# A change to a kernel

A Trainium2 kernel in raw Bass. Each change is traced through the code before it is run; then its result is given, and at the end why.

## The inputs

From the reference program:

~~~python
kernel_name = 'mk_gnn_resnorm_d2_gnn_r64_2f5480'
~~~

The reference program's inputs, by name, type and shape:

~~~text
x: float32 [50000, 128]
src: int32 [12500]
dst: int32 [12500]
edge_attr_128: float32 [12500, 128]
edge_type_8: int32 [12500]
L0_gnn_W_node: float32 [128, 128]
L0_gnn_b_node: float32 [128]
L0_gnn_W_edge: float32 [128, 128]
L0_gnn_b_edge: float32 [128]
L0_gnn_W_msg: float32 [128, 128]
L0_gnn_b_msg: float32 [128]
L1_gnn_W: float32 [2, 8, 128, 128]
L1_gnn_att_q: float32 [2, 128, 1]
L1_gnn_att_k: float32 [2, 128, 1]
L1_gnn_bias: float32 [2, 128]
~~~

## The kernel

This version passes the check below. Parts that the changes do not touch are left out, as marked.

~~~python
from contextlib import ExitStack
import concourse.bass as bass
from concourse import mybir
ALU = mybir.AluOpType
ACT = mybir.ActivationFunctionType
AX = mybir.AxisListType
F32 = mybir.dt.float32
BF16 = mybir.dt.bfloat16
I32 = mybir.dt.int32
U8 = mybir.dt.uint8
P = 128
EPS = 1e-5
SLOPE = 0.2
BIG = 1.0e30
SKIP = 1.0e6
G = 7
class Tally:
    def __init__(self, eng, sem):
        self.eng, self.sem, self.n = eng, sem, 0
    def of(self, ins):
        ins.then_inc(self.sem, 1)
        self.n += 1
        return ins
    def wait(self, n=None):
        self.eng.wait_ge(self.sem, self.n if n is None else n)
    def step(self, ins):
        self.of(ins)
        self.wait()
def graph_layers(nc, x, src, dst, ea, typ, w_node, b_node, w_edge, b_edge, w_msg, b_msg, w_rel, att_q,
                 att_k, bias, out):
    N, D = x.shape
    E = src.shape[0]
    R = w_rel.shape[1]
    TL = -(-E // P)
    NG = TL // G
    EP = P * TL
    QF, LAST = E // P, E % P
    GD = G * D
    HALVES = ((0, 512), (512, GD))
    SL = TL
    FULL, REST = E // SL, E % SL
    assert D == P and TL % G == 0 and NG % 2 == 0 and QF == TL - 1 and 0 < LAST < P
    assert FULL == P - 1 and 0 < REST < SL
    BR = 10
    BC = N // P // BR
    BREM = N - BC * BR * P
    assert BREM <= P and (N // P) % BR == 0
    SLOTS = 3
    K_A = 3
    K_H = [K_A + NG, K_A + NG + 2 + 10]
    K_M = [K_H[0] + 2, K_H[1] + 3]
    K_E = [K_M[0] + 10, BC + 1]
    HA = (7, 5)
    N0 = [(h + 1) * (R - 1) + 2 for h in HA]
    PIECES = 7
    N1 = [n + 2 * (PIECES - 1) + 8 for n in N0]
    N_S = [{N1[j] + s * (NG * (R - 1) - 1 - N1[j]) // HA[j]: s for s in range(HA[j])} for j in range(2)]
    CARRIES = ("turn", "turn", "max", None, "sum", "whole")
    W = 2 * BR + 2 * G
    XD, XS = 2 * BR, 2 * BR + G
    assert K_E[0] == K_H[1] and 0 < K_E[1] - K_M[1] < NG
    x1_table = nc.dram_tensor("x1_table", (EP, D), F32).ap()
    h1_table = nc.dram_tensor("h1_table", (EP, D), F32).ap()
    typ_rows = nc.dram_tensor("typ_rows", (TL, P), U8).ap()
    same_rows = nc.dram_tensor("same_rows", (TL, P), U8).ap()
    alpha_rows = nc.dram_tensor("alpha_rows", (TL, P), F32).ap()
    with ExitStack() as ctx:
        def sb(name, shape, dt=F32):
            return ctx.enter_context(nc.sbuf_tensor(name, shape, dt))
        def sem(name):
            return ctx.enter_context(nc.semaphore(name))
        xs = sb("xs", [P, TL, D])
        ys = sb("ys", [P, TL, D])
        xd = sb("xd", [P, TL, D])
        work = sb("work", [P, 2, GD])
        stage = sb("stage", [P, SLOTS * BR * D])
        opT = sb("opT", [P, 2, GD])
        typB = sb("typB", [P, 2, GD], U8)
        sameB = sb("sameB", [P, 2, GD], U8)
        wr = sb("wr", [P, R, D])
        q8c = sb("q8c", [P, TL, R])
        q8r = sb("q8r", [TL, R, P])
        mixed = sb("mixed", [P, 2, P])
        identS = sb("identS", [P, P + 2])
        carryF = sb("carryF", [TL, TL])
        carryB = sb("carryB", [TL, TL])
        relu_row = sb("relu_row", [P, 2, P])
        turn = sb("turn", [P, P + 1])
        far = sb("far", [1, TL])
        kpad = sb("kpad", [P, 2 * TL - 1])
        wqk = sb("wqk", [P, 2, R])
        qk = sb("qk", [P, 2, 2])
        k1col = sb("k1col", [P, 1])
        bcol = sb("bcol", [P, 8])
        first = sb("first", [P, 1])
        tail = sb("tail", [P, 1])
        skip = sb("skip", [P, 2])
        keep = sb("keep", [TL, 2])
        epsc = sb("epsc", [P, 1])
        srcI = sb("srcI", [P, TL], I32)
        dstG = sb("dstG", [P, TL], I32)
        outI = sb("outI", [P, TL], I32)
        posI = sb("posI", [P, TL], I32)
        src1 = sb("src1", [P, TL])
        rcpC = sb("rcpC", [P, TL])
        same, nxt, pre, suf, gate, rcp, qR, t0, keyed = (sb("r_" + n, [TL, P]) for n in
                                                          ("same", "next", "pre", "suf", "gate", "rcp", "q", "t0", "keyed"))
        lg_a, fm_a, mx_a = (sb("r_" + n, [P, P]) for n in ("lg", "fm", "m"))
        colbf = sb("colbf", [P, 2, SL + 1], BF16)
        st = sb("st", [P, 2, W, 6])
        sm = sb("sm", [P, 2, W, 2])
        df = sb("df", [P, 2, W])
        rs = sb("rs", [P, 2, W])
        nm = sb("nm", [P, 2, W])
        ps_y = ctx.enter_context(nc.psum_tensor("ps_y", [P, 2, 1024], F32))
        ps_t = ctx.enter_context(nc.psum_tensor("ps_t", [P, 1024], F32))
        ps_k = ctx.enter_context(nc.psum_tensor("ps_k", [P, 512], F32))
        ps_s = ctx.enter_context(nc.psum_tensor("ps_s", [P, 512], F32))
        ident = identS[:, 1:P + 1]
        sd = df
        m_node, m_edge = mixed[:, 0, :], mixed[:, 1, :]
        hot = mixed[0:TL].rearrange("p a b -> p (a b)").bitcast(U8).rearrange("p (r e) -> p r e", e=P)
        lg, fm, mx = (a[0:TL, :] for a in (lg_a, fm_a, mx_a))
        lgC, fmC, mxC = (a[:, 0:TL] for a in (lg_a, fm_a, mx_a))
        S0 = 6 * G
        def scr(n, width=1):
            return xd[:, S0 + n:S0 + n + width, :].rearrange("p a b -> p (a b)")
        srcR, typR, dstR, prevR, nextR = (scr(n)[0:TL, :].bitcast(I32) for n in range(5))
        dstS, aboveS, diffS, lowS = (scr(5 + n)[:, 0:SL].bitcast(I32) for n in range(4))
        srcF, dstF, outF = (scr(9 + n)[0:TL, :] for n in range(3))
        w_sm = scr(12, 3).rearrange("p (a b) -> p a b", a=3)
        w_mT = scr(15)
        diags = scr(16, 2)[0:TL, 0:2 * TL]
        spread = scr(18, 2)[0:TL, :]
        typ8, same8 = (scr(21 + n)[0:TL, 0:P // 4].bitcast(U8) for n in range(2))
        ones = scr(55)
        wT = xd[:, S0 + 23:S0 + 23 + 2 * R, :]
        w_all = xd[:, S0 + 23 + 2 * R:S0 + 23 + 4 * R, :]
        srcB = work[:, 0, :].bitcast(I32)
        stepT = work[:, 1, 0:GD // 2].bitcast(BF16)
        hits = work[:, 1, GD // 2:GD // 2 + G * SL // 2].bitcast(BF16).rearrange("p (t c) -> p t c", c=SL)
        def slot(c):
            b = c % SLOTS
            return stage[:, b * BR * D:(b + 1) * BR * D].rearrange("p (r d) -> p r d", d=D)
        def grp(t, g):
            return t[:, g * G:g * G + G, :]
        def cols_of(t, g):
            return grp(t, g).rearrange("p a b -> p (a b)")
        def grpc(t, g):
            return t[:, g * G:g * G + G]
        def home(n):
            g = n // (R - 1)
            return n % 2 if g == 0 else n % 3 if n % 3 < 2 else 1 + g
        def masked(n):
            return work[:, home(n), :] if home(n) < 2 else cols_of(xs, home(n) - 2)
        def earlier_use(n):
            return max((m for m in range(n) if home(m) == home(n)), default=None)
        def back(t):
            return ps_s[:, t * P:(t + 1) * P] if t < 4 else ps_k[:, (t - 4) * P:(t - 3) * P]
        def wide(ap, n):
            return ap.unsqueeze(2).to_broadcast([ap.shape[0], ap.shape[1], n])
        def mid(ap, n):
            return ap.unsqueeze(1).to_broadcast([ap.shape[0], n, ap.shape[1]])
        src_in = sem("src_in"); idx_in = sem("idx_in"); par_in = sem("par_in"); w0_in = sem("w0_in"); w1_in = sem("w1_in")
        ea_in = [sem(f"ea_in{c}") for c in range(NG // 2)]
        flags_out = sem("flags_out"); srcB_in = sem("srcB_in")
        typB_in = [sem(f"typB_in{u}") for u in range(2)]
        sameB_in = [sem(f"sameB_in{u}") for u in range(2)]
        bulk_in = [sem(f"bulk_in{b}") for b in range(SLOTS)]
        bulk_out = [sem(f"bulk_out{b}") for b in range(SLOTS)]
        xs_in = [[sem(f"xs_in{j}{u}") for u in range(2)] for j in range(3)]
        xd_in = [sem(f"xd_in{u}") for u in range(2)]
        tab_out = [[sem(f"tab_out{j}{u}") for u in range(2)] for j in range(2)]
        rows_out = sem("rows_out")
        skips = sem("skips"); consts = sem("consts"); fills = sem("fills")
        src_f = sem("src_f"); src_T = sem("src_T"); src_r = sem("src_r"); flags_f = sem("flags_f")
        dst_f = sem("dst_f"); dst_T = sem("dst_T"); dst_r = sem("dst_r")
        diag_r = sem("diag_r"); diag_p = sem("diag_p"); deg_r = sem("deg_r"); deg_T = sem("deg_T")
        wmT_p = sem("wmT_p"); wmT_s = sem("wmT_s"); wrT_p = sem("wrT_p"); wrT_s = sem("wrT_s")
        bsum_r = sem("bsum_r"); mix_p = sem("mix_p"); mix_s = sem("mix_s"); c_r = sem("c_r")
        wqk_p = sem("wqk_p"); wqk_s = sem("wqk_s"); prol_d = sem("prol_d"); k_r = sem("k_r")
        pro = sem("dve_steps")
        b_sum = sem("b_sum"); b_sd = sem("b_sd"); b_rs = sem("b_rs"); b_norm1 = sem("b_norm1"); b_norm2 = sem("b_norm2")
        p_step = sem("p_step"); p_row = sem("p_row"); p_ready = sem("p_ready")
        a_T = sem("a_T"); a_Ts = sem("a_Ts"); a_msg = sem("a_msg"); a_ys = sem("a_ys"); a_scan = sem("a_scan")
        a_norm = sem("a_norm")
        x_T = sem("x_T"); x_used = sem("x_used")
        f_sum = sem("f_sum"); f_sd = sem("f_sd"); f_rs = sem("f_rs")
        f_rows = [sem(f"f_rows{j}") for j in range(3)]
        f_q = [sem(f"f_q{j}") for j in range(2)]; f_qs = [sem(f"f_qs{j}") for j in range(2)]
        q_T = sem("q_T"); q_used = sem("q_used")
        cy_in = sem("cy_in"); cy_ps = sem("cy_ps")
        w_diff = sem("w_diff")
        m_T = [sem(f"m_T{j}") for j in range(2)]; m_Ts = [sem(f"m_Ts{j}") for j in range(2)]
        m_mask = [sem(f"m_mask{j}") for j in range(2)]; m_used = [sem(f"m_used{j}") for j in range(2)]
        m_ys = [sem(f"m_ys{j}") for j in range(2)]; m_k = [sem(f"m_k{j}") for j in range(2)]
        s_arg = [sem(f"s_arg{j}") for j in range(2)]; s_exp = [sem(f"s_exp{j}") for j in range(2)]
        s_alpha = [sem(f"s_alpha{j}") for j in range(2)]
        k_read = [sem(f"k_read{j}") for j in range(2)]
        al_out = sem("al_out"); al_in = [sem(f"al_in{i}") for i in range(NG - min(HA))]
        g_mul = [sem(f"g_mul{j}") for j in range(2)]
        g_scan = [sem(f"g_scan{j}") for j in range(2)]; g_act = [sem(f"g_act{j}") for j in range(2)]
        g_T = [sem(f"g_T{j}") for j in range(2)]; last_used = sem("last_used")
        refill = sem("refill")
        x_bulk = x[0:BC * BR * P].rearrange("(p r) d -> p r d", p=P)
        o_bulk = out[0:BC * BR * P].rearrange("(p r) d -> p r d", p=P)
        x1_rows = x1_table.rearrange("(t p) d -> p t d", p=P)
        h1_rows = h1_table.rearrange("(t p) d -> p t d", p=P)
        src_pad = src.unsqueeze(0)
        typ_flat = typ_rows.rearrange("t p -> (t p)").unsqueeze(0)
        same_flat = same_rows.rearrange("t p -> (t p)").unsqueeze(0)
        alpha_flat = alpha_rows.rearrange("t p -> (t p)").unsqueeze(0)
        def part(j, s):
            return int(s >= HA[j])
        def alpha_at(j, s):
            i = s - HA[j] * part(j, s)
            earlier = [(jj, ss) for jj in range(2) for ss in range(NG)
                       if ss - HA[jj] * part(jj, ss) == i and (jj, ss) <= (j, s)]
            return al_in[i], 16 * len(earlier)
        Q16 = QF // 16 * 16
        BLOCKS = ((0, Q16), (Q16, QF))
        WHOLE = ((0, 112), (112, FULL))
        N_IDX = 4 + 3 + 3 + 3 + 3 + 2
        N_PAR = 15
        block = ctx.enter_context(nc.Block())
        @block.sync
        def _(sp):
            def load_rows(dest, v, s):
                for lo, hi in BLOCKS:
                    sp.dma_start(dest[lo:hi, :], v[lo * P:hi * P].rearrange("(t p) -> t p", p=P)).then_inc(s, 16)
                sp.dma_start(dest[QF:TL, 0:LAST], v[QF * P:E].unsqueeze(0)).then_inc(s, 16)
            def src_spread(g):
                if (g + 1) * GD <= E:
                    sp.dma_start(srcB, src_pad[:, g * GD:(g + 1) * GD].to_broadcast([P, GD])).then_inc(srcB_in, 16)
                    return
                real = E - g * GD
                sp.dma_start(srcB[:, 0:real], src_pad[:, g * GD:E].to_broadcast([P, real])).then_inc(srcB_in, 16)
                sp.dma_start(srcB[:, real:GD], src_pad[:, 0:GD - real].to_broadcast([P, GD - real])).then_inc(srcB_in, 16)
            def same_spread(n):
                g = n % NG
                sp.dma_start(sameB[:, n % 2, :], same_flat[:, g * GD:(g + 1) * GD].to_broadcast([P, GD])).then_inc(sameB_in[n % 2], 16)
            def typ_spread(n):
                g = n % NG
                sp.dma_start(typB[:, n % 2, :], typ_flat[:, g * GD:(g + 1) * GD].to_broadcast([P, GD])).then_inc(typB_in[n % 2], 16)
            def edges(c):
                t0_, t1_ = 2 * c * G, min(2 * (c + 1) * G, QF)
                sp.dma_start(ys[:, t0_:t1_, :], ea[t0_ * P:t1_ * P].rearrange("(t p) d -> p t d", p=P)).then_inc(ea_in[c], 16)
                if t1_ == QF:
                    sp.dma_start(ys[0:LAST, QF, :], ea[QF * P:E]).then_inc(ea_in[c], 16)
                    sp.dma_start(ys[LAST:P, QF, :], ea[0:P - LAST]).then_inc(ea_in[c], 16)
            def bulk_step(k):
                b = (k - 1) % SLOTS
                sp.wait_ge(b_norm2, k)
                sp.dma_start(o_bulk[:, (k - 1) * BR:k * BR, :], slot(b)).then_inc(bulk_out[b], 16)
                if k + SLOTS - 1 > BC:
                    return
                sp.wait_ge(bulk_out[b], 16 * ((k - 1) // SLOTS + 1))
                if k + SLOTS - 1 == BC:
                    sp.dma_start(slot(b)[0:BREM, 0, :], x[BC * BR * P:N]).then_inc(bulk_in[b], 16)
                    return
                c = k + SLOTS - 1
                sp.dma_start(slot(b), x_bulk[:, c * BR:(c + 1) * BR, :]).then_inc(bulk_in[b], 16)
            load_rows(srcR, src, src_in)
            sp.dma_start(srcR[QF:TL, LAST:P], src[0:P - LAST].unsqueeze(0)).then_inc(src_in, 16)
            src_spread(0)
            sp.wait_ge(fills, 5)
            load_rows(dstR, dst, idx_in)
            sp.dma_start(prevR[0:1, 1:P], dst[0:P - 1].unsqueeze(0)).then_inc(idx_in, 16)
            sp.dma_start(prevR[1:QF, :], dst[P - 1:QF * P - 1].rearrange("(t p) -> t p", p=P)).then_inc(idx_in, 16)
            sp.dma_start(prevR[QF:TL, 0:LAST], dst[QF * P - 1:E - 1].unsqueeze(0)).then_inc(idx_in, 16)
            for lo, hi in BLOCKS:
                sp.dma_start(nextR[lo:hi, :], dst[lo * P + 1:hi * P + 1].rearrange("(t p) -> t p", p=P)).then_inc(idx_in, 16)
            sp.dma_start(nextR[QF:TL, 0:LAST - 1], dst[QF * P + 1:E].unsqueeze(0)).then_inc(idx_in, 16)
            for lo, hi in WHOLE:
                sp.dma_start(dstS[lo:hi, :], dst[lo * SL:hi * SL].rearrange("(p t) -> p t", t=SL)).then_inc(idx_in, 16)
            sp.dma_start(dstS[FULL:P, 0:REST], dst[FULL * SL:E].unsqueeze(0)).then_inc(idx_in, 16)
            for lo, hi in WHOLE:
                sp.dma_start(aboveS[lo + 1:hi + 1, :], dst[lo * SL:hi * SL].rearrange("(p t) -> p t", t=SL)).then_inc(idx_in, 16)
            load_rows(typR, typ, idx_in)
# ... lines 280 to 282 left out
                sp.dma_start(slot(c), x_bulk[:, c * BR:(c + 1) * BR, :]).then_inc(bulk_in[c], 16)
            sp.wait_ge(flags_f, 1)
            sp.dma_start(typ_rows, typ8).then_inc(flags_out, 16)
            sp.dma_start(same_rows, same8).then_inc(flags_out, 16)
            sp.wait_ge(p_step, 1)
            src_spread(1)
            sp.wait_ge(flags_out, 32)
            same_spread(0)
            same_spread(1)
            for c in range(2, SLOTS):
                sp.dma_start(slot(c), x_bulk[:, c * BR:(c + 1) * BR, :]).then_inc(bulk_in[c], 16)
            for k in range(1, K_A):
                bulk_step(k)
            edges(1)
            typ_spread(0)
            typ_spread(1)
            sp.dma_start(wr[:], w_rel[0].rearrange("r f g -> f r g")).then_inc(w0_in, 16)
            for g in range(NG + 1):
                if 0 < g < NG - 1:
                    sp.wait_ge(p_step, g + 1)
                    src_spread(g + 1)
                if g % 2 and g // 2 + 2 < NG // 2:
                    edges(g // 2 + 2)
                if g < NG:
                    sp.wait_ge(a_scan, g + 1)
                    same_spread(g + 2)
                if g:
                    sp.wait_ge(f_rows[0], g)
                    sp.dma_start(grp(x1_rows, g - 1), grp(xd, g - 1)).then_inc(tab_out[0][(g - 1) % 2], 16)
                    bulk_step(K_A + g - 1)
            def alpha_spread(j, half):
                lo, hi = (HA[j], NG) if half else (0, HA[j])
                sp.wait_ge(s_alpha[j], half + 1)
                sp.dma_start(alpha_rows[lo * G:hi * G, :] if not half else alpha_rows, lg[lo * G:hi * G, :] if not half else lg).then_inc(al_out, 16)
                sp.wait_ge(al_out, 16 * (2 * j + half + 1))
                sp.wait_ge(m_T[j], hi)
                for g in range(lo, hi):
                    sp.dma_start(cols_of(xs, g), alpha_flat[:, g * GD:(g + 1) * GD].to_broadcast([P, GD])).then_inc(alpha_at(j, g)[0], 16)
            def sums_step(j, g):
                sp.wait_ge(g_scan[j], g + 1)
                n = (1 + j) * NG + g + 2
                if n < 3 * NG:
                    same_spread(n)
            def h1_store(g):
                sp.wait_ge(f_rows[1], g + 1)
                sp.dma_start(grp(h1_rows, g), grp(ys, g)).then_inc(tab_out[1][g % 2], 16)
            for j in range(2):
                for k in range(K_H[j], K_M[j]):
                    bulk_step(k)
                for g in range(NG):
                    if K_M[j] + g < K_E[j]:
                        bulk_step(K_M[j] + g)
                    if j == 1 and K_M[j] + g == K_E[j]:
                        sp.wait_ge(b_norm2, BC + 1)
                        sp.dma_start(out[BC * BR * P:N], slot(BC)[0:BREM, 0, :]).then_inc(bulk_out[BC % SLOTS], 16)
                    for r in range(1, R):
                        n = g * (R - 1) + r - 1
                        if n == N0[j] + 2 * (PIECES - 1):
                            alpha_spread(j, 0)
                        if n in N_S[j]:
                            sums_step(j, N_S[j][n])
                            if j == 0 and N_S[j][n]:
                                h1_store(N_S[j][n] - 1)
                    sp.wait_ge(m_mask[j], (g + 1) * (R - 1))
                    n = j * NG + g + 2
                    if n < 2 * NG:
                        typ_spread(n)
                if j == 0:
                    h1_store(HA[0] - 1)
                    sp.wait_ge(m_used[0], NG * (R - 1))
                    sp.dma_start(wr[:], w_rel[1].rearrange("r f g -> f r g")).then_inc(w1_in, 16)
                alpha_spread(j, 1)
                for g in range(HA[j], NG):
                    sums_step(j, g)
                    if j == 0:
                        h1_store(g)
        @block.gpsimd
        def _(pool):
            nc.gpsimd.memset(dstR, N).then_inc(fills, 1)
            nc.gpsimd.memset(prevR, -1).then_inc(fills, 1)
            nc.gpsimd.memset(nextR, -1).then_inc(fills, 1)
            nc.gpsimd.memset(dstS, N).then_inc(fills, 1)
            nc.gpsimd.memset(aboveS, -1).then_inc(fills, 1)
            nc.gpsimd.memset(ones, 1.0).then_inc(consts, 1)
            nc.gpsimd.memset(epsc[:], EPS).then_inc(consts, 1)
            nc.gpsimd.memset(identS[:], 0.0).then_inc(consts, 1)
            nc.gpsimd.memset(turn[:], 0.0).then_inc(consts, 1)
            nc.gpsimd.memset(kpad[:], 0.0).then_inc(consts, 1)
            for j in range(2):
                nc.gpsimd.memset(skip[:, j:j + 1], 0.0).then_inc(consts, 1)
            pool.wait_ge(consts, 7)
            for j in range(2):
                nc.gpsimd.affine_select(out=skip[:, j:j + 1], in_=skip[:, j:j + 1], compare_op=ALU.is_ge, fill=-BIG,
                                        base=HA[j] * G - 1, pattern=[[0, 1]], channel_multiplier=-1).then_inc(skips, 1)
            nc.gpsimd.affine_select(out=identS[:], in_=identS[:], compare_op=ALU.not_equal, fill=1.0, base=1,
                                    pattern=[[-1, P + 2]], channel_multiplier=1).then_inc(consts, 1)
            def gather(g, buf, table, idx, sems, bound=None):
                u = g % 2
                if g >= 2:
                    pool.wait_ge(sems[u], 16 * G * (g // 2))
                for t in range(g * G, g * G + G):
                    extra = {} if bound is None else dict(bounds_check=bound, oob_is_err=False)
                    nc.gpsimd.indirect_dma_start(
                        out=buf[:, t, :], out_offset=None, in_=table,
                        in_offset=bass.IndirectOffsetOnAxis(ap=idx[:, t:t + 1], axis=0), **extra).then_inc(sems[u], 16)
            pool.wait_ge(src_r, 1)
            for g in range(NG):
                if g == 1:
                    pool.wait_ge(c_r, 1)
                elif g:
                    pool.wait_ge(a_scan, g - 1)
                gather(g, xs, x, srcI, xs_in[0])
                if g == 0:
                    pool.wait_ge(dst_r, 1)
                elif g == 1:
                    pool.wait_ge(a_ys, 1)
                if g * G + G > S0 and (g - 1) * G + G <= S0:
                    pool.wait_ge(prol_d, 1)
                    pool.wait_ge(flags_out, 32)
                    pool.wait_ge(mix_s, 2)
                    pool.wait_ge(wqk_s, 1)
                gather(g, xd, x, dstG, xd_in)
            for j in range(2):
                pool.wait_ge(p_ready, 1)
                if j == 1:
                    for g in range(NG):
                        pool.wait_ge(g_mul[0], g + 1)
                        nc.gpsimd.tensor_copy(grp(xs, g), mid(relu_row[:, 0, :], G)).then_inc(refill, 1)
                for u in range(2):
                    pool.wait_ge(tab_out[j][u], 16 * NG // 2)
                for g in range(NG):
                    pool.wait_ge((a_norm, refill)[j], g + 1)
                    gather(g, xs, (x1_table, h1_table)[j], posI, xs_in[j + 1], EP - 1)
            for b in range(SLOTS):
                pool.wait_ge(bulk_out[b], 16 * len(range(b, BC + 1, SLOTS)))
            for g in range(NG):
                pool.wait_ge(f_rows[2], g + 1)
                for t in range(g * G, g * G + G):
                    nc.gpsimd.indirect_dma_start(
                        out=out, out_offset=bass.IndirectOffsetOnAxis(ap=outI[:, t:t + 1], axis=0),
                        in_=xd[:, t, :], in_offset=None, bounds_check=N - 1, oob_is_err=False).then_inc(rows_out, 16)
            pool.wait_ge(rows_out, 16 * TL)
        @block.tensor
        def _(pe):
            identQ = ident[0:TL, 0:TL]
            pe.wait_ge(consts, 8)
            pe.wait_ge(src_f, 1)
            pe.transpose(ps_s[:, 0:TL], srcF, identQ).then_inc(src_T, 1)
            pe.wait_ge(dst_f, 1)
            pe.transpose(ps_t[:, 512:512 + TL], dstF, identQ)
            pe.transpose(ps_t[:, 512 + P:512 + P + TL], outF, identQ).then_inc(dst_T, 1)
            pe.wait_ge(diag_r, 1)
            pe.matmul(ps_k[0:TL, P:P + 2 * TL], ones[0:TL, 0:TL], diags, start=True, stop=True).then_inc(diag_p, 1)
            pe.wait_ge(par_in, 16 * N_PAR)
            pe.transpose(ps_t[:, 0:P], w_sm[:, 0, :], ident).then_inc(wmT_p, 1)
            for a in range(2 * R):
                mm = pe.transpose(ps_y[:, a // R, a % R * P:(a % R + 1) * P], w_all[:, a, :], ident)
            mm.then_inc(wrT_p, 1)
            pe.wait_ge(wmT_s, 1)
            pe.matmul(ps_t[:, P:2 * P], w_sm[:, 1, :], w_mT, start=True, stop=True)
            pe.matmul(ps_t[:, 2 * P:3 * P], w_sm[:, 2, :], w_mT, start=True, stop=True)
            pe.wait_ge(bsum_r, 1)
            pe.matmul(ps_t[:, 3 * P:3 * P + 1], w_mT, bcol[:, 2:3], start=True, stop=True).then_inc(mix_p, 1)
            uses = [0]
            def carry_product(mat, rhs, n):
                uses[0] += 1
                pe.wait_ge(cy_in, uses[0])
                pe.matmul(ps_s[0:TL, 0:n], mat[:], rhs, start=True, stop=True).then_inc(cy_ps, 1)
            def carry_turn():
                uses[0] += 1
                pe.wait_ge(cy_in, uses[0])
                pe.transpose(ps_s[:, 0:P], turn[:, 0:P], ident).then_inc(cy_ps, 1)
            carry_product(carryF, t0[:, P - 1:P], 1)
            pe.wait_ge(deg_r, 1)
            pe.transpose(ps_s[:, 3 * P:3 * P + TL], rcp[:], identQ).then_inc(deg_T, 1)
            pe.wait_ge(mix_s, 2)
            turned = [0]
            def turn_group(buf, g):
                pe.wait_ge(a_Ts, turned[0])
                for t in range(g * G, g * G + G):
                    mm = pe.transpose(ps_t[:, (t - g * G) * P:(t - g * G + 1) * P], buf[:, t, :], ident)
                mm.then_inc(a_T, 1)
                turned[0] += 1
            def query_scores(j, g, ready, n):
                pe.wait_ge(ready, n)
                if g:
                    pe.wait_ge(f_qs[j], g)
                for t in range(G):
                    mm = pe.matmul(ps_k[:, 3 * P + t * R:3 * P + (t + 1) * R], ys[:, g * G + t, :], wqk[:, j, :], start=True, stop=True)
                mm.then_inc(f_q[j], 1)
            def positions(g):
                pe.wait_ge(p_step, g + 1)
                for t in range(G):
                    o = ps_y[:, 1, t * P:t * P + SL + 1]
                    pe.matmul(o, stepT[:, t * P:(t + 1) * P], colbf[:, 0, :], start=True, stop=False)
                    mm = pe.matmul(o, stepT[:, t * P:(t + 1) * P], colbf[:, 1, :], start=False, stop=True)
                mm.then_inc(p_row, 1)
            def turn_xs(g):
                pe.wait_ge(xs_in[0][g % 2], (g // 2 + 1) * (16 * G))
                turn_group(xs, g)
            def messages(g):
                if g % 2 == 0:
                    pe.wait_ge(ea_in[g // 2], 16 if g < NG - 2 else 48)
                turn_group(ys, g)
                pe.wait_ge(a_Ts, turned[0])
                if g:
                    pe.wait_ge(a_ys, g)
                for lo, hi in HALVES:
                    pe.matmul(ps_y[:, 0, lo:hi], m_node, opT[:, 0, lo:hi], start=True, stop=False)
                    mm = pe.matmul(ps_y[:, 0, lo:hi], m_edge, opT[:, 1, lo:hi], start=False, stop=True)
                mm.then_inc(a_msg, 1)
            def rows_scores(g):
                pe.wait_ge(f_rows[0], g + 1)
                turn_group(xd, g)
                pe.wait_ge(x_used, min(g + 2, NG))
                query_scores(0, g, a_Ts, turned[0])
            pe.wait_ge(wrT_s, 1)
            pe.wait_ge(c_r, 1)
# ... lines 501 to 527 left out
            def ps_t_free(*until):
                for s_, n in held[0]:
                    pe.wait_ge(s_, n)
                held[0] = until
            def layer(j):
                def turn_rows(g):
                    pe.wait_ge(xs_in[j + 1][g % 2], (g // 2 + 1) * (16 * G))
                    ps_t_free((m_Ts[j], g + 1))
                    for t in range(G):
                        mm = pe.transpose(ps_t[:, t * P:(t + 1) * P], xs[:, g * G + t, :], ident)
                    mm.then_inc(m_T[j], 1)
# ... lines 539 to 551 left out
                def carry(p):
                    kind = CARRIES[p] if p < len(CARRIES) else None
                    if kind == "turn":
                        carry_turn()
                    elif kind == "max":
                        carry_product(carryB, mx[:, 0:1], 1)
                    elif kind == "sum":
                        carry_product(carryF, fm[:, P - 1:P], 1)
                    elif kind == "whole":
                        carry_product(carryB, rcp[:, 0:1], 1)
# ... lines 562 to 579 left out
                def key_scores(g):
                    h = part(j, g)
                    first, last = (HA[j] * G, TL - 1) if h else (0, HA[j] * G - 1)
                    pe.wait_ge(m_ys[j], g + 1)
                    if g == HA[j]:
                        pe.wait_ge(k_read[j], 1)
                    for t in range(g * G, g * G + G):
                        mm = pe.matmul(ps_k[0:TL, h * P:(h + 1) * P], kpad[:, TL - 1 - t:2 * TL - 1 - t], ys[:, t, :],
                                       start=(t == first), stop=(t == last), skip_group_check=True)
                    if g * G + G - 1 == last:
                        mm.then_inc(m_k[j], 1)
# ... lines 591 to 620 left out
            def copy(o, i_):
                return a.activation(o, i_, ACT.Copy)
            def out_of_psum(o, i_, producer, n, done):
                act.wait_ge(producer, n)
                copy(o, i_).then_inc(done, 1)
# ... lines 626 to 646 left out
            def root(k, lo, hi):
                h = k % 2
                return a.activation(sd[:, h, lo:hi], df[:, h, lo:hi], ACT.Sqrt, bias=epsc[:, 0:1], scale=1.0 / D)
            def bulk_norm(k, half, rows=range(BR)):
                h, c, done = k % 2, k - half, (b_norm1, b_norm2)[half]
                for r in rows:
                    n = half * BR + r
                    ins = a.activation(slot(c)[:, r, :], slot(c)[:, r, :], ACT.Identity,
                                       bias=nm[:, h, n:n + 1], scale=rs[:, h, n:n + 1])
                if rows[-1] == BR - 1:
                    ins.then_inc(done, 1)
            def bulk_step(k, first=True, second=True):
                act.wait_ge(b_sum, k + 1)
                root(k, 0 if first else BR, 2 * BR if second else BR).then_inc(b_sd, 1)
                act.wait_ge(b_rs, k + 1)
                if first:
                    bulk_norm(k, 0)
                if second:
                    bulk_norm(k, 1)
            def norm_rows(buf, g, h, o, done):
                for t in range(G):
                    ins = a.activation(buf[:, g * G + t, :], buf[:, g * G + t, :], ACT.Identity,
                                       bias=nm[:, h, o + t:o + t + 1], scale=rs[:, h, o + t:o + t + 1])
                ins.then_inc(done, 1)
            def query_scores_out(j, g):
                out_of_psum(grp(q8c, g), ps_k[:, 3 * P:3 * P + G * R].rearrange("p (t r) -> p t r", r=R), f_q[j], g + 1, f_qs[j])
            turned = [0]
            def turned_out(o):
                turned[0] += 1
                out_of_psum(o, ps_t[:, 0:GD], a_T, turned[0], a_Ts)
            def messages_out(g):
                act.wait_ge(a_msg, g + 1)
                a.activation(cols_of(ys, g), ps_y[:, 0, 0:GD], ACT.Identity, bias=bcol[:, 4:5]).then_inc(a_ys, 1)
# ... lines 680 to 716 left out
                def rows_T(g):
                    if g >= 2:
                        act.wait_ge(m_mask[j], (g - 1) * (R - 1))
                        act.wait_ge(m_used[j], (g - 1) * (R - 1))
                    out_of_psum(opT[:, g % 2, :], ps_t[:, 0:GD], m_T[j], g + 1, m_Ts[j])
                def products_out(g):
                    out_of_psum(cols_of(ys, g), ps_y[:, g % 2, 0:GD], m_used[j], (g + 1) * (R - 1), m_ys[j])
                for k in range(K_H[j], K_M[j]):
                    bulk_step(k)
                def relu_sums(g):
                    act.wait_ge(g_scan[j], g + 1)
                    a.activation(cols_of(ys, g), cols_of(ys, g), ACT.Relu, bias=bcol[:, 5 + j:6 + j]).then_inc(g_act[j], 1)
                def h1_out(g):
                    act.wait_ge(g_T[0], g + 1)
                    copy(cols_of(ys, g), ps_t[:, 0:GD]).then_inc(f_rows[1], 1)
                    copy(grp(q8c, g), ps_t[:, GD:GD + G * R].rearrange("p (t r) -> p t r", r=R)).then_inc(f_qs[1], 1)
                def last_norm(g):
                    act.wait_ge(f_sum, g + 1)
                    root(g, XD, XD + G).then_inc(f_sd, 1)
                    act.wait_ge(f_rs, g + 1)
                    norm_rows(xd, g, g % 2, XD, f_rows[2])
# ... lines 738 to 766 left out
        def _(dve):
            v = nc.vector
            T = Tally(dve, pro)
            STT, TT, TS = v.scalar_tensor_tensor, v.tensor_tensor, v.tensor_scalar
# ... lines 771 to 804 left out
            def spread_steps(g):
                dve.wait_ge(srcB_in, 16 * (g + 1 if g < NG - 1 else g + 2))
                TS(stepT, srcB, first[:, 0:1], None, ALU.is_ge).then_inc(p_step, 1)
# ... lines 808 to 819 left out
            def hand_over():
                uses[0] += 1
                dve.sem_inc(cy_in, 1)
            def take():
                dve.wait_ge(cy_ps, uses[0])
            def carried():
                hand_over()
                take()
# ... lines 828 to 844 left out
            def sums(k, lo, hi):
                stats, s2, d = (a[:, k % 2, lo:hi] for a in (st, sm, df))
                T.wait()
                T.of(TT(s2, stats[:, :, 1:3], stats[:, :, 4:6], ALU.add))
                T.step(TT(d, stats[:, :, 1], stats[:, :, 4], ALU.subtract))
                T.step(STT(d, d, 32.0, d, ALU.mult, ALU.mult))
                return TT(d, d, s2[:, :, 1], ALU.add)
            def scales(k, lo, hi):
                dev, s2, r_, n_ = (a[:, k % 2, lo:hi] for a in (sd, sm, rs, nm))
                T.step(v.reciprocal(r_, dev))
                return STT(n_, s2[:, :, 0], -0.5, r_, ALU.mult, ALU.mult)
            def bulk_first(k, rows=range(BR)):
                dve.wait_ge(bulk_in[k % SLOTS], 16 * (k // SLOTS + 1))
                for r in rows:
                    T.of(v.bn_stats(st[:, k % 2, r, :], slot(k)[:, r, :]))
            def bulk_shift(k):
                dve.wait_ge(b_norm1, k)
                T.of(TT(slot(k - 1), slot(k - 1), mid(relu_row[:, 1, :], BR), ALU.add))
            def bulk_second(k, rows=range(BR)):
                for r in rows:
                    if r == 0:
                        T.wait()
                    T.of(v.bn_stats(st[:, k % 2, BR + r, :], slot(k - 1)[:, r, :]))
            def bulk_sums(k, lo=0, hi=2 * BR):
                sums(k, lo, hi).then_inc(b_sum, 1)
            def bulk_scales(k, lo=0, hi=2 * BR):
                dve.wait_ge(b_sd, k + 1)
                scales(k, lo, hi).then_inc(b_rs, 1)
            def bulk_step(k, first=True, second=True):
                if first:
                    bulk_first(k)
                if second:
                    bulk_shift(k)
                    bulk_second(k)
                bulk_sums(k, 0 if first else BR, 2 * BR if second else BR)
                bulk_scales(k, 0 if first else BR, 2 * BR if second else BR)
            def bulk_piece(n, k):
                if n < 2:
                    bulk_first(k, range(n * BR // 2, (n + 1) * BR // 2))
                elif n == 2:
                    bulk_shift(k)
                elif n < 5:
                    bulk_second(k, range((n - 3) * BR // 2, (n - 2) * BR // 2))
                elif n == 5:
                    bulk_sums(k)
                elif n == 7:
                    bulk_scales(k)
            def row_stats(buf, g, h, o):
                for t in range(G):
                    T.of(v.bn_stats(st[:, h, o + t, :], buf[:, g * G + t, :]))
            def search(g, between):
                dve.wait_ge(p_row, g + 1)
                rows = ps_y[:, 1, :].rearrange("p (t c) -> p t c", c=P)[:, 0:G, :]
                mine = wide(grpc(src1, g), SL)
                T.of(TS(grpc(mxC, g), rows[:, :, SL], float(SL), None, ALU.mult))
                for n, (op, o, red) in enumerate(((ALU.is_le, fmC, ALU.add), (ALU.is_equal, lgC, ALU.max))):
                    T.of(TT(hits, rows[:, :, 0:SL], mine, op))
                    found = T.n
                    between(2 * n)
                    T.wait(found)
                    T.of(v.tensor_reduce(grpc(o, g), hits, AX.X, red))
                    found = T.n
                    between(2 * n + 1)
                    T.wait(found)
            def running_sums(g, n, done):
                dve.wait_ge(sameB_in[n % 2], 16 * (n // 2 + 1))
                ins = scan(cols_of(ys, g), sameB[:, n % 2, :], cols_of(ys, g), tail[:, 0:1] if g else 0.0, ALU.mult, ALU.add)
                if g < NG - 1:
                    T.step(ins)
                    ins = v.tensor_copy(tail[:], ys[:, g * G + G - 1, P - 1:P])
                ins.then_inc(done, 1)
            bulk_step(0, second=False)
            for k in range(1, K_A):
                bulk_step(k)
            for g in range(NG):
                u = g % 2
                k = K_A + g
                h = k % 2
                dve.wait_ge(a_ys, g + 1)
                running_sums(g, g, a_scan)
                row_stats(xs, g, h, XS)
                bulk_first(k)
                dve.wait_ge(x_T, g + 1)
                dve.wait_ge(xd_in[u], (g // 2 + 1) * (16 * G))
                for t in range(G):
                    c = g * G + t
                    T.of(STT(xd[:, c, :], back(t), rcpC[:, c:c + 1], xd[:, c, :], ALU.mult, ALU.add))
                T.wait()
                dve.sem_inc(x_used, 1)
                row_stats(xd, g, h, XD)
                search(g, lambda n: bulk_shift(k) if n == 0 else bulk_second(k, range((n - 1) * 4, min(n * 4, BR))))
                sums(k, 0, W).then_inc(b_sum, 1)
                if g < NG - 1:
                    spread_steps(g + 1)
                else:
                    T.step(TT(fmC, fmC, mxC, ALU.add))
                    T.step(TS(lgC, lgC, -SKIP, SKIP - SL - 1.0, ALU.mult, ALU.add))
                    T.step(TT(lgC, lgC, fmC, ALU.add))
                    T.step(v.tensor_copy(posI[:], lgC))
                    dve.sem_inc(p_ready, 1)
                dve.wait_ge(b_sd, k + 1)
                scales(k, 0, W).then_inc(b_rs, 1)
            for r in range(R):
                T.of(TS(hot[:, r, :], rcp[:], float(r), None, ALU.is_equal))
            for j in range(2):
                for k in range(K_H[j], K_M[j]):
                    bulk_step(k)
                if j == 1:
                    T.step(v.tensor_copy(kpad[:, TL - 1:TL], k1col[:]))
                    dve.sem_inc(k_r, 1)
                dve.wait_ge((w0_in, w1_in)[j], 16)
                T.step(TT(wr[:, 1:R, :], wr[:, 1:R, :], mid(wr[:, 0, :], R - 1), ALU.subtract))
                dve.sem_inc(w_diff, 1)
                T.step(TS(t0[:], nxt[:], -1.0, 1.0, ALU.mult, ALU.add))
                dve.wait_ge(q_T, j + 1)
                T.step(TT(q8r[:], ps_y[0:TL, 1, :].rearrange("p (r e) -> p r e", e=P), mid(t0[:], R), ALU.mult))
                dve.sem_inc(q_used, 1)
                for r in range(R):
                    T.of(scan(q8r[:, r, ::-1], nxt[:, ::-1], q8r[:, r, ::-1], 0.0, ALU.mult, ALU.add))
                T.wait()
                hand_over()
                def own_queries():
                    take()
                    for r in range(R):
                        T.of(STT(q8r[:, r, :], suf[:], ps_s[0:TL, r:r + 1], q8r[:, r, :], ALU.mult, ALU.add))
                    T.wait()
                    T.step(TT(q8r[:], q8r[:], hot[:], ALU.mult))
                    T.step(v.tensor_reduce(qR[:], q8r[:].rearrange("p r e -> p e r"), AX.X, ALU.add))
                def chain(p, half):
                    if p == 0:
                        dve.wait_ge(m_k[j], half + 1)
                        if half:
                            dve.wait_ge(al_out, 16 * (2 * j + 1))
                            T.step(TT(keyed[:], keyed[:], ps_k[0:TL, P:2 * P], ALU.add))
                            T.step(STT(lg, keyed[:], SLOPE, keyed[:], ALU.mult, ALU.max))
                        else:
                            T.step(TT(keyed[:], qR[:], ps_k[0:TL, 0:P], ALU.add))
                            dve.sem_inc(k_read[j], 1)
                            T.step(STT(lg, keyed[:], SLOPE, keyed[:], ALU.mult, ALU.max))
                            dve.wait_ge(skips, 2)
                            T.step(TS(lg, lg, skip[0:TL, j:j + 1], None, ALU.add))
                        T.step(scan(fm, gate[:], lg, -BIG, ALU.add, ALU.max))
                        T.step(v.tensor_copy(turn[0:TL, 0:1], fm[:, P - 1:P]))
                        hand_over()
                    elif p == 1:
                        take()
                        T.of(scan(turn[0:1, 1:TL + 1], far[0:1, :], ps_s[0:1, 0:TL], -BIG, ALU.add, ALU.max))
                        T.step(v.memset(turn[0:1, 0:1], -BIG))
                        hand_over()
                    elif p == 2:
                        take()
                        T.step(v.tensor_copy(mx[:, 0:1], ps_s[0:TL, 0:1]))
                        T.step(scan(fm, gate[:], lg, mx[:, 0:1], ALU.add, ALU.max))
                        T.step(TT(t0[:], nxt[:], fm, ALU.mult))
                        T.step(TT(t0[:], fm, t0[:], ALU.subtract))
                        T.step(scan(mx[:, ::-1], nxt[:, ::-1], t0[:, ::-1], 0.0, ALU.mult, ALU.add))
                        hand_over()
                    elif p == 3:
                        take()
                        T.step(STT(mx, suf[:], ps_s[0:TL, 0:1], mx, ALU.mult, ALU.add))
                        if half:
                            T.of(TT(keep[:, 0:1], keep[:, 0:1], mx[:, P - 1:P], ALU.subtract))
                        else:
                            T.of(v.tensor_copy(keep[:, 0:1], mx[:, P - 1:P]))
                        T.step(TT(lg, lg, mx, ALU.subtract))
                        dve.sem_inc(s_arg[j], 1)
                    elif p == 4:
                        dve.wait_ge(s_exp[j], half + 1)
                        T.step(scan(fm, same[:], lg, 0.0, ALU.mult, ALU.add))
                        hand_over()
                    elif p == 5:
                        take()
                        T.step(STT(fm, pre[:], ps_s[0:TL, 0:1], fm, ALU.mult, ALU.add))
                        T.step(TT(t0[:], nxt[:], fm, ALU.mult))
                        T.step(TT(t0[:], fm, t0[:], ALU.subtract))
                        T.step(scan(rcp[:, ::-1], nxt[:, ::-1], t0[:, ::-1], 0.0, ALU.mult, ALU.add))
                        hand_over()
                    elif p == 6:
                        take()
                        T.step(STT(rcp[:], suf[:], ps_s[0:TL, 0:1], rcp[:], ALU.mult, ALU.add))
                        T.step(TS(rcp[:], rcp[:], 1e-16, None, ALU.add))
                        if not half:
                            T.step(v.tensor_copy(keep[:, 1:2], rcp[:, P - 1:P]))
                        T.step(v.reciprocal(rcp[:], rcp[:]))
                        T.step(TT(lg, lg, rcp[:], ALU.mult))
                        dve.sem_inc(s_alpha[j], 1)
                def own_part():
                    T.step(TT(keep[:, 1:2], keep[:, 1:2], rcp[:, P - 1:P], ALU.mult))
                    T.step(TT(keep[:, 1:2], keep[:, 1:2], keep[:, 0:1], ALU.mult))
                    carried()
                    T.step(TT(tail[:], tail[:], ps_s[:, 0:1], ALU.mult))
                def weighted(g):
                    dve.wait_ge(*alpha_at(j, g))
                    TT(cols_of(ys, g), cols_of(xs, g), cols_of(ys, g), ALU.mult).then_inc(g_mul[j], 1)
                    dve.wait_ge(g_mul[j], g + 1)
                    running_sums(g, (1 + j) * NG + g, g_scan[j])
                def last_rows(g):
                    dve.wait_ge(g_T[1], g + 1)
                    T.step(TT(cols_of(xd, g), ps_t[:, 0:GD], cols_of(xd, g), ALU.add))
                    dve.sem_inc(last_used, 1)
                    row_stats(xd, g, g % 2, XD)
                    sums(g, XD, XD + G).then_inc(f_sum, 1)
                def last_scales(g):
                    dve.wait_ge(f_sd, g + 1)
                    scales(g, XD, XD + G).then_inc(f_rs, 1)
                for g in range(NG):
                    k = K_M[j] + g
                    m = j * NG + g
                    dve.wait_ge(m_Ts[j], g + 1)
                    dve.wait_ge(typB_in[m % 2], 16 * (m // 2 + 1))
                    piece = bulk_piece if k < K_E[j] else lambda n, k: None
                    piece(0, k)
                    for r in range(1, R):
                        n = g * (R - 1) + r - 1
                        if earlier_use(n) is not None:
                            dve.wait_ge(m_used[j], earlier_use(n) + 1)
                        STT(masked(n), typB[:, m % 2, :], float(r), opT[:, g % 2, :],
                            ALU.is_equal, ALU.mult).then_inc(m_mask[j], 1)
                        piece(r, k)
                        if n >= N0[j] and (n - N0[j]) % 2 == 0:
                            chain((n - N0[j]) // 2, 0)
                        if n in N_S[j]:
                            weighted(N_S[j][n])
                        if j == 1 and n - 4 in N_S[j]:
                            last_rows(N_S[j][n - 4])
                        if j == 1 and n - 5 in N_S[j]:
                            last_scales(N_S[j][n - 5])
                    if g == 2:
                        own_queries()
                    if j == 1 and k == K_E[j]:
                        bulk_step(BC + 1, first=False)
                for p in range(PIECES):
                    chain(p, 1)
# ... lines 1078 to 1086 left out
_INS = ['x', 'src', 'dst', 'edge_attr_128', 'edge_type_8', 'L0_gnn_W_node', 'L0_gnn_b_node', 'L0_gnn_W_edge',
        'L0_gnn_b_edge', 'L0_gnn_W_msg', 'L0_gnn_b_msg', 'L1_gnn_W', 'L1_gnn_att_q', 'L1_gnn_att_k', 'L1_gnn_bias']
def kernel(**inputs):
# ... lines 1090 to 1094 left out
    for name in _INS:
        a = np.ascontiguousarray(inputs[name])
        arrays[f"in_{name}"] = a
        args.append(nc.dram_tensor(f"in_{name}", a.shape, mybir.dt.from_np(a.dtype), kind="ExternalInput").ap())
    args.append(nc.dram_tensor("out_0", inputs["x"].shape, F32, kind="ExternalOutput").ap())
# ... lines 1100 to 1103 left out
~~~

## The check

Each version is built for the chip and then run in the instruction-level simulator with its race detector on. The run must end, and the outputs must be finite and agree with the reference within bounds. A version can fail by a data race, a semaphore race, a deadlock, NaN or inf, wrong values, a read of memory that it has not written, or a refusal by the build. The simulator fills memory that was never written with NaN and refuses most reads of bytes that still belong to an earlier tile.

## Change 1, to the kernel above

~~~diff
--- before.py
+++ after.py
@@ -171,7 +171,7 @@
         xs_in = [[sem(f"xs_in{j}{u}") for u in range(2)] for j in range(3)]
         xd_in = [sem(f"xd_in{u}") for u in range(2)]
         tab_out = [[sem(f"tab_out{j}{u}") for u in range(2)] for j in range(2)]
-        rows_out = sem("rows_out")
+        rows_out = sem("rows_out"); rested = sem("rested")
         skips = sem("skips"); consts = sem("consts"); fills = sem("fills")
         src_f = sem("src_f"); src_T = sem("src_T"); src_r = sem("src_r"); flags_f = sem("flags_f")
         dst_f = sem("dst_f"); dst_T = sem("dst_T"); dst_r = sem("dst_r")
@@ -385,6 +385,13 @@
                     nc.gpsimd.indirect_dma_start(
                         out=buf[:, t, :], out_offset=None, in_=table,
                         in_offset=bass.IndirectOffsetOnAxis(ap=idx[:, t:t + 1], axis=0), **extra).then_inc(sems[u], 16)
+            rests = [0]
+            def rest():
+                for _ in range(3):
+                    if rests[0]:
+                        pool.wait_ge(rested, rests[0])
+                    nc.gpsimd.memset(qR[:, 0:56].bitcast(U8), 0).then_inc(rested, 1)
+                    rests[0] += 1
             pool.wait_ge(src_r, 1)
             for g in range(NG):
                 if g == 1:
@@ -392,6 +399,7 @@
                 elif g:
                     pool.wait_ge(a_scan, g - 1)
                 gather(g, xs, x, srcI, xs_in[0])
+                rest()
                 if g == 0:
                     pool.wait_ge(dst_r, 1)
                 elif g == 1:
@@ -969,6 +977,7 @@
                         T.of(STT(q8r[:, r, :], suf[:], ps_s[0:TL, r:r + 1], q8r[:, r, :], ALU.mult, ALU.add))
                     T.wait()
                     T.step(TT(q8r[:], q8r[:], hot[:], ALU.mult))
+                    dve.wait_ge(rested, 3 * NG)
                     T.step(v.tensor_reduce(qR[:], q8r[:].rearrange("p r e -> p e r"), AX.X, ALU.add))
                 def chain(p, half):
                     if p == 0:
~~~

### Trace

1. Hunks in order.
 - Hunk 1 adds one semaphore, `rested`.
 - Hunk 2 adds `rest()` on the Pool queue: three memsets of `qR[:, 0:56].bitcast(U8)`, each with +1 on `rested`, and each except the very first behind `pool.wait_ge(rested, rests[0])`.
 - Hunk 3 calls `rest()` in the first gather loop, once per g, between the `xs` gather and the `xd` gather.
 - Hunk 4 puts `dve.wait_ge(rested, 3 * NG)` before the `tensor_reduce` into `qR` in `own_queries`.

2. Sizes. `scr(55)` is tile 42+55 = 97 of `xd`, so TL is at least 98. TL is a multiple of 14, and TL = 98 with NG = 14 fits the asserts and the index names. The numbers below use NG = 14, but the new wait is written as `3 * NG`, so it follows NG in any case.

3. Does the extra semaphore fit? The declarations sum as follows: up to `rows_out` 37, up to `k_r` 63, `pro` 64, up to `a_norm` 78, up to `w_diff` 95, the `m_` pairs 107, `s_` and `k_read` 115, `al_out` and nine `al_in` 125, the rest 135. With `rested` the total is 136, under the 256 per core that the Trainium skill gives in its architecture overview. No memory is added.

4. Is the memset legal? `qR` is an SBUF tensor of [98, 128] F32. The slice 0:56 is 224 bytes per partition, and the bitcast to U8 gives [98, 224] from partition 0. The operand is SBUF, so Pool may write it, and a one-byte dtype may start anywhere. The value 0 is in range for U8. The code already bitcasts sliced F32 rows to U8 for `typ8`. Nothing is refused here.

5. Memset against memset.
 - At g = 0, the first memset has no wait and takes `rested` to 1, the second waits 1, and the third waits 2.
 - At g = 1, the waits are 3, 4, 5.
 - At g = 7, `rests[0]` enters at 21, so the waits are 21, 22, 23.
 - At g = 13, the waits are 39, 40, 41, and the last increment gives 42.

 Each wait asks for exactly the number of increments issued before it, and only Pool memsets increment. No other increment can meet such a wait, and overlapping writes are ordered by completion.

6. Could Pool block for ever? Each new wait depends only on an earlier Pool memset, already issued. After `rest()` at g = 0 comes `dst_r`, and after it at g = 1 comes `a_ys`; neither producer waits on `rested` in the printed lines. The only outside waiter is DVE in `own_queries`.

7. Could DVE wait for a value that Pool gives only later? `own_queries()` runs at `if g == 2` of the layer loop, after DVE has issued all 14 `running_sums(g, g, a_scan)`. Pool reaches its last `rest()` at g = 13 after `wait_ge(a_scan, 12)`, which DVE has long supplied. The `xd` gather waits at g = 6 (`prol_d`, `flags_out`, `mix_s`, `wqk_s`) concern the prologue, and `gather` waits only for DMAs two groups back. So `rested` reaches 42 without `own_queries`. The layer-1 call waits for the same 42, already reached. No cycle closes.

8. Do the new writes collide with the real contents of `qR`? The writer is `T.step(v.tensor_reduce(qR[:], ...))`; the reader is `TT(keyed[:], qR[:], ps_k[0:TL, 0:P], ALU.add)` in `chain(0, 0)`. The reduce comes after the wait for 42, so all 42 memsets have completed, and no later memset exists: the `for j` loop on Pool has no `rest()`. The reduce writes all 128 columns, so the zeros are fully replaced. `chain(0, 0)` starts at n = N0, where N0[0] = 8(R-1)+2 lies in g = 8 and N0[1] in g = 6, both after g = 2. Layer 1's reduce follows layer 0's read on DVE with `T.step` waits between.

9. Does any earlier user touch `qR`? The memsets start just after `src_r`, while the DVE prologue still works on `dst` and the degrees. The printed lines show no other use of `qR`: the degree carry reads `t0`, the degree transpose reads `rcp`, and `hot` is built from `rcp`. The DVE prologue is partly left out, so a scratch use there remains open and is not assumed.

10. Does the delay expose something on the neighbours? The `xd` gathers start later, but DVE waits `xd_in[u]` for the full count, and the `xs` gathers are waited on through `xs_in`. No consumer relies on time. The memsets do not touch `xs`, `xd` or the index tiles, and port sharing with DVE only blocks for a while.

11. Weighing: the riskiest new access is the last Pool memset of `qR` against the DVE reduce, closed by `dve.wait_ge(rested, 3 * NG)`, whose 42 equals the 42 increments. The remaining doubt is a hidden prologue use of `qR`. The forecast is that the version passes, somewhat slower.

Verdict before the run: it passes the check (chance of passing: 82 in 100).

### Result

The version passed the check. It also gave the right result on a Trainium2 chip.

## Why change 1 passed

A near version failed with a data race:

~~~text
RaceCondition: Single-core race (core 0)
WRITE(r_q) without proper synchronization with prior op WRITE(r_q) which is Pool instruction #251, but this WRITE is only synchronized with Pool instructions through #250.
Prior Instruction I-1232 :  PL Memset wait:S[rested]>=41 out=[dt.uint8@r_q_set:[[512, 98], [1, 224]]] mode=Const constant=0  update:S[rested]++1
Current Instruction I-8071 : DVE TensorReduce wait:S[dve_steps]>=986 out=[dt.float32@r_q_set:[[128, 98], [1, 128]]] in=[dt.float32@q8r_set:[[1024, 98], [1, 128], [128, 8]]] op=AluOpType.add axis=AxisListType.X  update:S[dve_steps]++1
~~~

From that version to this one:

~~~diff
--- before.py
+++ after.py
@@ -978,4 +978,5 @@
                     T.wait()
                     T.step(TT(q8r[:], q8r[:], hot[:], ALU.mult))
+                    dve.wait_ge(rested, 3 * NG)
                     T.step(v.tensor_reduce(qR[:], q8r[:].rearrange("p r e -> p e r"), AX.X, ALU.add))
                 def chain(p, half):
~~~

The riskiest pair is the last Pool memset of `qR[:, 0:56]` against the DVE `tensor_reduce`, which writes all 128 columns of the same 98 partitions. `dve.wait_ge(rested, 3 * NG)` orders them. `rest()` runs once per g, so 14 × 3 = 42 increments exist, and 42 is reached only when every memset has completed.

The near version lacks only that line. Its message names this pair: I-1232, the memset behind `rested>=41` (the 42nd), against I-8071, the reduce, whose only printed wait is on `dve_steps`. DVE was ordered with Pool through #250, not #251. Likely the order through #250 comes from the `xd_in` waits: the last `xd` gathers are issued after #251, and #251 had waited for 41 increments, so #250 had completed while #251 was only issued.

The deciding rule is that an order on another engine's write needs a wait on its completion. The message states it for this pair, and the Trainium skill's architecture overview says that engines synchronise only through semaphores.

There is no deadlock: Pool's last `rest()` needs `a_scan` 12, which DVE supplies before layer 0 begins. Layer 1 repeats the wait for 42, which already holds. The first reader of `qR`, `chain(0, 0)`, comes after the reduce.

The trace in hindsight. The forecast was right. Step 8 decided it: the wait for 42 precedes the reduce, and no Pool memset follows. Step 5 supplies the count, and the near message's `rested>=41` agrees with its last wait. Step 7 rightly excludes a cycle. TL = 98 from step 2 appears in the message's access pattern, and the 136 semaphores of step 3 recount correctly. Step 9 left open a use of `qR` in the omitted prologue; the pass shows no conflict that the detector catches there, and the chip run gave the right result.

To carry over. When a second engine is given writes to a tile that another engine later overwrites, recount its increments over the whole loop and check that the overwriting engine waits for that full count, since even an ordering that covers all but the last write still races.
